# A change to a kernel

A Trainium2 kernel in raw Bass. Each change is traced through the code before it is run; then its result is given, and at the end why.

## The inputs

From the reference program:

~~~python
kernel_name = 'mk_prb_d1_jaxref_r4_de97dd'
_drawn_inputs = setup_inputs
def setup_inputs(seed: int=0):
    np.random.seed(seed)
    _w = jnp.asarray
    def _L0_attn_setup():
        import jax, jax.numpy as jnp
        import numpy as np
        D_IN = 256
        D_OUT = 256
        key = jax.random.key(seed)
        kx, kq, kk, kv = jax.random.split(key, 4)
        B, S = (4, 512)
        scale = 1.0 / np.sqrt(D_IN)
        return {'x': jax.random.normal(kx, (B, S, D_IN), dtype=jnp.float32), 'Wq': jax.random.normal(kq, (D_IN, D_OUT), dtype=jnp.float32) * scale, 'Wk': jax.random.normal(kk, (D_IN, D_OUT), dtype=jnp.float32) * scale, 'Wv': jax.random.normal(kv, (D_IN, D_OUT), dtype=jnp.float32) * scale}
    _L0_attn_in = _L0_attn_setup()
    def _L0_ffn_setup():
        import jax, jax.numpy as jnp
        import numpy as np
        DMODEL = 256
        N_EXPERTS = 16
        EXPERT_SIZE = 64
        K = 4
        key = jax.random.key(seed)
        k1, k2, k3, k4 = jax.random.split(key, 4)
        std_sel = 1.0 / np.sqrt(DMODEL)
        std_val = 1.0 / np.sqrt(N_EXPERTS * EXPERT_SIZE)
        return {'x': jax.random.normal(k1, (4, 512, DMODEL), dtype=jnp.float32), 'expert_sel': jax.random.normal(k2, (N_EXPERTS, DMODEL), dtype=jnp.float32) * std_sel, 'keys': jax.random.normal(k3, (N_EXPERTS, DMODEL, EXPERT_SIZE), dtype=jnp.float32) * std_sel, 'values': jax.random.normal(k4, (N_EXPERTS, EXPERT_SIZE, DMODEL), dtype=jnp.float32) * std_val, 'route_scale': jnp.ones((1,), dtype=jnp.float32)}
    _L0_ffn_in = _L0_ffn_setup()
    _d = {'L0_attn_x': _L0_attn_in['x'], 'L0_attn_Wq': _L0_attn_in['Wq'], 'L0_attn_Wk': _L0_attn_in['Wk'], 'L0_attn_Wv': _L0_attn_in['Wv'], 'L0_ffn_expert_sel': _L0_ffn_in['expert_sel'], 'L0_ffn_keys': _L0_ffn_in['keys'], 'L0_ffn_values': _L0_ffn_in['values'], 'L0_ffn_route_scale': _L0_ffn_in['route_scale']}
    _x0 = _d['L0_attn_x']
    _d['L0_attn_x'] = jax.random.normal(jax.random.fold_in(jax.random.key(seed), 1), (16, 1024, 256), dtype=_x0.dtype)
    del _x0
    return _d
def setup_inputs(seed=0):
    import zlib
    import numpy as np
    out = dict(_drawn_inputs(seed))
    spreads = {}
    factors = {}
    for name, (base, spread) in spreads.items():
        noise = np.random.default_rng([zlib.crc32(name.encode()), seed]).standard_normal(out[name].shape)
        drawn = base * np.exp(spread * noise) if base else spread * noise
        out[name] = jnp.asarray(drawn.astype(out[name].dtype))
    for name, factor in factors.items():
        out[name] = (out[name] * factor).astype(out[name].dtype)
    return out
~~~

## The kernel

This version passes the check below. Lines that stand in the diff are not repeated here, as marked.

~~~python
from contextlib import ExitStack
import concourse.bass as bass
from concourse import mybir
P = 128
F32 = mybir.dt.float32
F32R = mybir.dt.float32r
ALU = mybir.AluOpType
ACT = mybir.ActivationFunctionType
AX = mybir.AxisListType
NB, S, D = 16, 1024, 256
NE, ES, TOPK = 16, 64, 4
HID = NE * ES
DC = D // P
NT = S // P
HC = HID // P
BLK = 256
NBLK = S // BLK
UPB = HC // 2
NU = NBLK * UPB
VW = D + NE
EPS = 1e-5
BIG = 3.0e38
def ring_jobs(prep, rest):
    jobs = []
    for i in range(NT):
        if prep:
# ... lines 27 to 43 stand in the diff
class Period:
# ... lines 45 to 50 stand in the diff
        return self.turn * (2 * each) + (each * self.half + more)
# ... lines 52 to 58 stand in the diff
        return self.at(N1 - 1, N0 - 1 + self.index_no_gate(job) + 1)
# ... lines 60 to 66 stand in the diff
    def __init__(self):
        self.turn, self.half, self.last, self.par = 0, -1, False, 1
# ... lines 69 to 89 stand in the diff
            return ctx.enter_context(nc.sbuf_tensor(name, shape, dt))
        def psum(name, shape):
            return ctx.enter_context(nc.psum_tensor(name, shape, F32))
        def sem(name):
            return ctx.enter_context(nc.semaphore(name))
        a_hi, a_lo = (sb(f"a_{s}", [P, DC, D], F32R) for s in ("hi", "lo"))
        wv_hi, wv_lo = (sb(f"wv_{s}", [P, DC, VW], F32R) for s in ("hi", "lo"))
        up_hi, up_lo = (sb(f"up_{s}", [P, DC, HID], F32R) for s in ("hi", "lo"))
        dn_hi, dn_lo = (sb(f"dn_{s}", [P, HC, D], F32R) for s in ("hi", "lo"))
        xbuf = sb("xbuf", [P, 2, NT, D])
        xn = sb("xn", [P, NT, D])
        xt_hi, xt_lo = (sb(f"xt_{s}", [P, 2, DC, S], F32R) for s in ("hi", "lo"))
        q_hi, q_lo = (sb(f"q_{s}", [P, DC, S], F32R) for s in ("hi", "lo"))
        v_hi, v_lo = (sb(f"v_{s}", [P, NT, D], F32R) for s in ("hi", "lo"))
        prob = sb("prob", [P, S])
        pt_hi, pt_lo = (sb(f"pt_{s}", [P, NT, P], F32R) for s in ("hi", "lo"))
        hid = sb("hid", [P, 2, 2, BLK])
        h_hi, h_lo = (sb(f"h_{s}", [P, 2, 2, BLK], F32R) for s in ("hi", "lo"))
        gates = sb("gates", [P, NBLK, HC, BLK])
        ident = sb("ident", [P, P])
        mask = sb("mask", [P, P])
        stats = sb("stats", [P, NT, 6])
        meanvar = sb("meanvar", [P, NT, 2])
        vareps = sb("vareps", [P, NT])
        minus_half = sb("minus_half", [P, NT])
        rstd = sb("rstd", [P, NT])
        neg_max = sb("neg_max", [P, NT])
        row_sum = sb("row_sum", [P, NT])
        row_inv = sb("row_inv", [P, NT])
        e_logit = sb("e_logit", [P, NT, NE])
        e_plus = sb("e_plus", [P, NT, NE])
        sel_prob = sb("sel_prob", [P, NT, NE + 4])
        top8 = sb("top8", [P, NT, 8])
        others = sb("others", [P, NT, NE + 4])
        chosen = sb("chosen", [P, NT, NE])
# ... lines 125 to 132 stand in the diff
        cut = [0]
        def stage(n):
            cut[0] += n
            return raw[:, cut[0] - n:cut[0]]
        wqt_raw = stage(DC * D).rearrange("p (c n) -> p c n", c=DC)
        wkt_raw = stage(DC * D).rearrange("p (c n) -> p c n", c=DC)
        a_raw = stage(DC * D)
        wvs_raw = stage(DC * VW)
# ... lines 141 to 152 stand in the diff
        dn_in = sem("dn_in")
        const_in = sem("const_in")
        consts_set = sem("consts_set")
        a_full = sem("a_full")
# ... lines 157 to 162 stand in the diff
        rstd_ready = sem("rstd_ready")
        xn_ready = sem("xn_ready")
        ring_full = sem("ring_full")
        ring_hi = sem("ring_hi")
        ring_free = sem("ring_free")
        scores_full = sem("scores_full")
        diag_masked = sem("diag_masked")
        max_ready = sem("max_ready")
        exp_done = sem("exp_done")
        inv_ready = sem("inv_ready")
        pv_full = sem("pv_full")
        up_full = sem("up_full")
        h_ready = sem("h_ready")
        h_high = sem("h_high")
        h_low = sem("h_low")
        acc_full = sem("acc_full")
        x_updates = sem("x_updates")
        choice = sem("choice")
        gates_ready = sem("gates_ready")
        scratch_in = sem("scratch_in")
# ... lines 183 to 189 stand in the diff
            return view[bass.ds(n, 1)].rearrange("b p t d -> p (b t) d")
        block = ctx.enter_context(nc.Block())
        def periods(engine, body):
            with engine.Fori(0, NB // 2 - 1) as turn:
                body(Period(turn, 0))
                body(Period(turn, 1))
            body(Period(NB // 2 - 1, 0))
            body(Period(NB // 2 - 1, 1, last=True))
# ... lines 198 to 215 stand in the diff
                                                                       k * BLK:(k + 1) * BLK]
                    sp.dma_start(gates[half * ES:(half + 1) * ES, k],
# ... lines 218 to 247 stand in the diff
                store(3)
            periods(sp, period)
# ... lines 250 to 277 stand in the diff
                act.wait_ge(ring_full, q.filled(job))
# ... lines 279 to 285 stand in the diff
                    ins = copy(pt_hi[:, 4 * j:4 * j + n].rearrange("p a b -> p (a b)"), bank[:, 0:n * P])
                elif kind == "V":
                    t = job[1]
                    copy(v_hi[:, t], bank[:, 0:D])
# ... lines 290 to 309 stand in the diff
                    n, banks = key_split(i)
                    act.wait_ge(max_ready, q.at(NT, i + 1))
                    nc.scalar.activation(prob[:, 0:n * banks].rearrange("p (a b) -> p a b", a=banks),
                                         ps_s[:, 0:banks, 0:n], ACT.Exp, bias=neg_max[:, i:i + 1],
                                         accum_out=row_sum[:, i:i + 1]).then_inc(exp_done, 1)
                    round_unit(q, i)
                    if not q.last:
                        for j in T_AT.get(i, []):
                            round_job(q, ("T", j))
                    for j in range(i // 4 + 1):
                        round_job(q, ("PT", i, j))
                round_unit(q, 8)
                for s in q.tail:
                    if s[0] == "U":
                        round_unit(q, s[1])
                    elif s[0] != "G":
                        round_job(q, s)
            periods(act, period)
        @block.vector
        def _(dve):
            dve.sem_inc(h_ready, 2)
            dve.sem_inc(x_updates, 1)
# ... lines 332 to 361 stand in the diff
                    lo = pt_lo[:, 4 * j:4 * j + n].rearrange("p a b -> p (a b)")
                    hi = pt_hi[:, 4 * j:4 * j + n].rearrange("p a b -> p (a b)")
                    src = bank[:, 0:n * P]
                elif kind == "V":
                    t = job[1]
                    lo, src, hi = v_lo[:, t], bank[:, 0:D], v_hi[:, t]
# ... lines 368 to 374 stand in the diff
                dve.wait_ge(up_full, q.at(NU, u + 1))
                if u % UPB == 0:
                    dve.wait_ge(gates_in[k], q.at(32, 32))
                nc.vector.scalar_tensor_tensor(
                    out=hid[:, u % 2].rearrange("p a b -> p (a b)"),
                    in0=ps_u[u % 2][:].rearrange("p a b -> p (a b)"), scalar=0.0,
                    in1=gates[:, k, c:c + 2].rearrange("p a b -> p (a b)"),
                    op0=ALU.max, op1=ALU.mult).then_inc(h_ready, 1)
            def unit_low(q, u):
                dve.wait_ge(h_high, q.at(NU, u + 1))
                nc.vector.tensor_tensor(h_lo[:, u % 2], hid[:, u % 2], h_hi[:, u % 2].bitcast(F32),
                                        ALU.subtract).then_inc(h_low, 1)
            def add_experts(q, k):
                dve.wait_ge(acc_full, q.at(NBLK, k + 1))
                dve.wait_ge(x_updates, q.update(("moe", k)) - 1)
                xs = xbuf[:, q.par, 2 * k:2 * k + 2]
                nc.vector.tensor_tensor(xs, ps_acc[:], xs, ALU.add).then_inc(x_updates, 1)
            def add_attention(q, i):
                dve.wait_ge(exp_done, q.at(NT, 1 + i + 1))
                nc.vector.reciprocal(row_inv[:, i:i + 1], row_sum[:, i:i + 1]).then_inc(inv_ready, 1)
                dve.wait_ge(inv_ready, q.at(NT, i + 1))
                dve.wait_ge(pv_full, q.at(NT, i + 1))
                dve.wait_ge(x_updates, q.update(("attn", i)) - 1)
                xs = xbuf[:, q.par, i]
                nc.vector.scalar_tensor_tensor(out=xs, in0=ps_pv[:, 0:D], scalar=row_inv[:, i:i + 1],
                                               in1=xs, op0=ALU.mult, op1=ALU.add).then_inc(x_updates, 1)
            def row_max(q, i):
                n, banks = key_split(i)
                dve.wait_ge(scores_full, q.at(NT, i + 1))
                diag = ps_s[:, banks - 1, n - P:n]
                nc.vector.tensor_tensor(diag, diag, mask[:], ALU.min).then_inc(diag_masked, 1)
                dve.wait_ge(diag_masked, q.at(NT, i + 1))
# ... lines 407 to 413 stand in the diff
                    wait_apart(dve, choice, q.at(N_CHOICE, N_CHOICE + done[0]), passed)
# ... lines 415 to 459 stand in the diff
                        statistics(q, STATS_AT[i])
                    unit_low(q, i)
                    if i == 4:
                        add_experts(q, 0)
                    if not q.last:
                        for j in T_AT.get(i, []):
                            take_low(q, ("T", j))
                    if i:
                        add_attention(q, i - 1)
                    for j in range(i // 4 + 1):
                        take_low(q, ("PT", i, j))
                gated(q, 8)
                unit_low(q, 8)
                add_experts(q, 1)
                add_attention(q, 7)
# ... lines 475 to 485 stand in the diff
            periods(dve, period)
        @block.tensor
        def _(pe):
            def three(out_ap, pairs):
                n = len(pairs)
                for m, (s_hi, s_lo, m_hi, m_lo) in enumerate(pairs):
                    nc.tensor.matmul(out_ap, s_hi, m_hi, start=(m == 0), stop=False)
                    nc.tensor.matmul(out_ap, s_hi, m_lo, start=False, stop=False)
                    ins = nc.tensor.matmul(out_ap, s_lo, m_hi, start=False, stop=(m == n - 1))
                return ins
# ... lines 496 to 502 stand in the diff
                    pe.wait_ge(xn_ready, q.at(NT, NT + 2 * j + 2))
                    for c in range(DC):
                        for t in range(2):
                            ins = nc.tensor.transpose(bank[:, c * BLK + t * P:c * BLK + (t + 1) * P],
                                                      xn[:, 2 * j + t, c * P:(c + 1) * P], ident[:])
                elif kind == "PT":
                    i, j = job[1:]
                    pe.wait_ge(exp_done, q.at(NT, 1 + i + 1))
                    for m in range(min(4, i + 1 - 4 * j)):
                        kt = 4 * j + m
                        ins = nc.tensor.transpose(bank[:, m * P:(m + 1) * P],
# ... lines 514 to 532 stand in the diff
                pe.wait_ge(exp_done, q.at(NT, 1 + i))
                n, banks = key_split(i)
                qs = slice(i * P, (i + 1) * P)
                for b in range(banks):
                    ks = slice(b * n, b * n + max(n, 256))
                    ins = three(ps_s[:, b, 0:max(n, 256)],
                                [(q_hi[:, c, qs], q_lo[:, c, qs],
                                  xt_hi[:, q.par, c, ks], xt_lo[:, q.par, c, ks]) for c in range(DC)])
                ins.then_inc(scores_full, 1)
            def attend(q, i):
                pe.wait_ge(ring_free, q.filled(("PT", i, i // 4)))
                pe.wait_ge(x_updates, q.update(("attn", i - 1)) if i else q.at(NUPD, 1))
                three(ps_pv[:, 0:D], [(pt_hi[:, kt], pt_lo[:, kt], v_hi[:, kt], v_lo[:, kt])
                                      for kt in range(i + 1)]).then_inc(pv_full, 1)
            def up(q, u):
                pe.wait_ge(h_ready, q.at(NU, u + 1))
                tok = slice(u // UPB * BLK, (u // UPB + 1) * BLK)
                for m in range(2):
                    hc = 2 * (u % UPB) + m
                    hs = slice(hc * P, (hc + 1) * P)
                    ins = three(ps_u[u % 2][:, m], [(up_hi[:, c, hs], up_lo[:, c, hs],
                                                     xt_hi[:, q.par, c, tok], xt_lo[:, q.par, c, tok])
                                                    for c in range(DC)])
                ins.then_inc(up_full, 1)
            def down(q, u):
                k = u // UPB
                pe.wait_ge(h_low, q.at(NU, u + 1))
                if u % UPB == 0:
                    pe.wait_ge(x_updates, q.update(("moe", k - 1)) if k else q.at(NUPD, 1))
                for m in range(2):
                    hc = 2 * (u % UPB) + m
                    for t in range(2):
                        ts = slice(t * P, (t + 1) * P)
                        first = u % UPB == 0 and m == 0 and t == 0
                        final = u % UPB == UPB - 1 and m == 1
                        hi, lo = h_hi[:, u % 2, m, ts], h_lo[:, u % 2, m, ts]
                        nc.tensor.matmul(ps_acc[:, t], hi, dn_hi[:, hc], start=first, stop=False,
                                         skip_group_check=True)
                        nc.tensor.matmul(ps_acc[:, t], hi, dn_lo[:, hc], start=False, stop=False,
                                         skip_group_check=True)
                        ins = nc.tensor.matmul(ps_acc[:, t], lo, dn_hi[:, hc], start=False, stop=final,
                                               skip_group_check=True)
                if u % UPB == UPB - 1:
                    ins.then_inc(acc_full, 1)
            def unit(q, u):
                up(q, u)
                if u:
                    down(q, u - 1)
# ... lines 581 to 598 stand in the diff
                    if not q.last:
                        for j in T_AT.get(i, []):
                            ring(q, ("T", j))
                    if i:
                        attend(q, i - 1)
                    for j in range(i // 4 + 1):
                        ring(q, ("PT", i, j))
                unit(q, 8)
                attend(q, 7)
                for s in q.tail:
                    if s[0] == "U":
                        unit(q, s[1])
                    else:
                        ring(q, s)
                down(q, NU - 1)
            periods(pe, period)
def kernel(**inputs):
    import numpy as np
    import concourse.bacc as bacc
    from concourse.bass_utils import run_bass_kernel_spmd
    def laid(name):
        return np.asarray(inputs[name])
    arrays = {
        "x": laid("L0_attn_x"),
        "wqt": laid("L0_attn_Wq").T,
        "wkt": laid("L0_attn_Wk").T,
        "wvs": np.concatenate([laid("L0_attn_Wv"), laid("L0_ffn_expert_sel").T], axis=1),
        "keys": laid("L0_ffn_keys").transpose(1, 0, 2).reshape(D, HID),
        "values": laid("L0_ffn_values").reshape(HID, D),
        "route": laid("L0_ffn_route_scale").reshape(1, 1),
        "ident": np.eye(P, dtype=np.float32),
        "mask": np.where(np.tri(P, dtype=bool), np.float32(BIG), np.float32(-BIG)),
    }
    arrays = {k: np.ascontiguousarray(a) for k, a in arrays.items()}
    nc = bacc.Bacc("TRN2", target_bir_lowering=False, num_devices=1)
    args = [nc.dram_tensor(f"in_{k}", a.shape, mybir.dt.from_np(a.dtype), kind="ExternalInput").ap()
            for k, a in arrays.items()]
    out = nc.dram_tensor("out_0", (NB, S, D), F32, kind="ExternalOutput").ap()
    build(nc, *args, out)
    r = run_bass_kernel_spmd(nc, [{f"in_{k}": a for k, a in arrays.items()}], core_ids=[0])
    return r.results[0]["out_0"]
~~~

## The check

Each version is built for the chip and then run in the instruction-level simulator with its race detector on. The run must end, and the outputs must be finite and agree with the reference within bounds. A version can fail by a data race, a semaphore race, a deadlock, NaN or inf, wrong values, a read of memory that it has not written, or a refusal by the build. The simulator fills memory that was never written with NaN and refuses most reads of bytes that still belong to an earlier tile.

## Change 1, to the kernel above

~~~diff
--- before.py
+++ after.py
@@ -27,17 +27,35 @@
             jobs += [("T", j) for j in T_AT.get(i, [])]
         jobs += [("PT", i, j) for j in range(i // 4 + 1)]
     return jobs + [s for s in rest if s[0] in "VQG"]
-T_AT = {6: [0, 1], 7: [2, 3]}
-STATS_AT = {2: [0, 1], 3: [2, 3], 4: [4, 5], 5: [6, 7]}
-TAIL = ([("V", t) for t in range(4)] + [("U", 9)] + [("V", t) for t in range(4, 8)]
-        + [("U", 10), ("U", 11), ("Q", 0), ("U", 12), ("G",), ("Q", 1), ("U", 13), ("U", 14),
-           ("U", 15), ("Q", 2), ("Q", 3)])
+STATS_AT = {0: [0, 1], 1: [2, 3], 2: [4, 5], 3: [6, 7]}
+NORM_AT = {4: [0, 1, 2], 5: [3, 4, 5], 6: [6, 7]}
+T_AT = {4: [0], 5: [1], 6: [2], 7: [3]}
+TAIL = [("V", t) for t in range(NT)]
+TAIL += [("U", 9), ("Q", 0), ("U", 10), ("Q", 1), ("U", 11), ("U", 12), ("Q", 2), ("G",), ("U", 13),
+         ("U", 14), ("U", 15), ("Q", 3)]
+CHOOSE_AT = (9, 10, 11, 12)
+HALF = NT // 2
+EARLY = 6
 TAIL_LAST = [("U", u) for u in range(9, NU)]
-START_JOBS = ([("T", j) for j in range(4)] + [("V", t) for t in range(NT)]
-              + [("Q", j) for j in range(4)] + [("G",)])
+START_JOBS = [("T", 0), ("T", 1), ("V", 0), ("V", 1), ("T", 2), ("V", 2), ("V", 3), ("T", 3), ("V", 4),
+              ("V", 5), ("V", 6), ("V", 7), ("Q", 0), ("Q", 1), ("Q", 2), ("G",), ("Q", 3)]
 JOBS = ring_jobs(True, TAIL)
 JOBS_LAST = ring_jobs(False, TAIL_LAST)
 N0, N1 = len(START_JOBS), len(JOBS)
+AFTER_Q1 = N1 - 1 - JOBS.index(("Q", 1))
+assert AFTER_Q1 == N0 - 1 - START_JOBS.index(("Q", 1))
+def ring_banks(jobs):
+    banks, need, attn, rest = [], [], 0, 0
+    for job in jobs:
+        if job[0] in "VQG" or jobs is START_JOBS:
+            banks.append(0 if job == ("Q", 3) else (2, 3, 0, 1)[rest % 4])
+            rest += 1
+        else:
+            banks.append(attn % 2)
+            attn += 1
+        before = [n for n, b in enumerate(banks[:-1]) if b == banks[-1]]
+        need.append(before[-1] + 1 if before else None)
+    return banks, need
 UPDATES = [("attn", 0), ("attn", 1), ("attn", 2), ("moe", 0), ("attn", 3), ("attn", 4), ("attn", 5),
            ("attn", 6), ("moe", 1), ("attn", 7), ("moe", 2), ("moe", 3)]
 NUPD = len(UPDATES)
@@ -45,6 +63,7 @@
     def __init__(self, turn, half, last=False):
         self.turn, self.half, self.last = turn, half, last
         self.par = half
+        self.looped = not isinstance(turn, int)
         self.jobs = JOBS_LAST if last else JOBS
         self.tail = TAIL_LAST if last else TAIL
     def at(self, each, more):
@@ -52,7 +71,7 @@
     def row(self, ahead=0):
         return self.at(1, ahead)
     def bank(self, job):
-        return (N0 + N1 * self.half + self.jobs.index(job)) % 2
+        return ring_banks(self.jobs)[0][self.jobs.index(job)]
     def filled(self, job):
         return self.at(N1, N0 + self.jobs.index(job) + 1)
     def rounded(self, job):
@@ -60,7 +79,7 @@
     def index_no_gate(self, job):
         return [j for j in self.jobs if j[0] != "G"].index(job)
     def reusable(self, job):
-        return self.at(N1, N0 + self.jobs.index(job) - 1)
+        return self.at(N1, N0 + (ring_banks(self.jobs)[1][self.jobs.index(job)] or 0))
     def update(self, u):
         return self.at(NUPD, 1 + UPDATES.index(u) + 1)
 class Start(Period):
@@ -69,21 +88,19 @@
         self.jobs, self.tail = START_JOBS, []
     def at(self, each, more):
         return each * self.half + more
-    def bank(self, job):
-        return self.jobs.index(job) % 2
     def filled(self, job):
         return self.jobs.index(job) + 1
     def rounded(self, job):
         return self.index_no_gate(job) + 1
     def reusable(self, job):
-        return self.jobs.index(job) - 1
+        return ring_banks(self.jobs)[1][self.jobs.index(job)]
 def wait_apart(engine, sem, value, passed):
     engine.wait_ge(sem, value)
     engine.sem_inc(passed, 1)
 def key_split(i):
     ext = (i + 1) * P
     return (ext, 1) if ext <= 512 else (ext // 2, 2)
-def build(nc, x, wqt, wkt, wvs, keys, values, route, ident_in, mask_in, out):
+def build(nc, x, wqt, wkt, wvs, keys, values, route, ident_dram, mask_dram, out):
     ctx = ExitStack()
     with ctx:
         def sb(name, shape, dt=F32):
@@ -125,8 +142,7 @@
         gate_sum = sb("gate_sum", [P, NT])
         gate_max = sb("gate_max", [P, NT])
         gate_inv = sb("gate_inv", [P, NT])
-        gate_scale = sb("gate_scale", [P, NT])
-        gate_tok = sb("gate_tok", [P, NT, NE])
+        gate_tok = sb("gate_tok", [P, NE, NT])
         gate_t = sb("gate_t", [P, P])
         route_sb = sb("route_sb", [P, 1])
         raw = gates[:].rearrange("p a b c -> p (a b c)")
@@ -141,12 +157,14 @@
         up_raw = stage(DC * HID)
         dn_raw = stage(HC * D)
         ps_s = psum("ps_s", [P, 2, 512])
-        ps_ring = [psum(f"ps_ring{i}", [P, 512]) for i in range(2)]
+        ps_ring = [psum(f"ps_ring{i}", [P, 512])[:] for i in range(2)] + [ps_s[:, i] for i in range(2)]
         ps_pv = psum("ps_pv", [P, 512])
         ps_acc = psum("ps_acc", [P, 2, D])
         ps_u = [psum(f"ps_u{i}", [P, 2, BLK]) for i in range(2)]
         gate_dram = nc.dram_tensor("gate_scratch", (NE, S), F32, kind="Internal").ap()
-        x_in = sem("x_in")
+        x_early = sem("x_early")
+        x_late = sem("x_late")
+        ident_in = sem("ident_in")
         wq_in = sem("wq_in")
         wv_in = sem("wv_in")
         up_in = sem("up_in")
@@ -157,6 +175,8 @@
         a_scaled = sem("a_scaled")
         w_hi = sem("w_hi")
         w_lo = sem("w_lo")
+        experts_hi = sem("experts_hi")
+        experts_lo = sem("experts_lo")
         stats_done = sem("stats_done")
         aggr_done = sem("aggr_done")
         var_ready = sem("var_ready")
@@ -183,7 +203,7 @@
         gates_in = [sem(f"gates_in{k}") for k in range(NBLK)]
         stored = sem("stored")
         passed = sem("passed")
-        N_CHOICE = 10
+        N_CHOICE = 9
         rows = x.rearrange("b (t p) d -> b p t d", p=P)
         out_rows = out.rearrange("b (t p) d -> b p t d", p=P)
         def one_row(view, n):
@@ -198,18 +218,24 @@
         @block.sync
         def _(sp):
             sp.sem_inc(stored, 1)
-            sp.dma_start(xbuf[:, 0], one_row(rows, 0)).then_inc(x_in, 16)
+            def load(n, buf, tiles, into):
+                sp.dma_start(xbuf[:, buf, tiles], one_row(rows, n)[:, tiles]).then_inc(into, 16)
+            early, late = slice(0, EARLY), slice(EARLY, NT)
+            load(0, 0, early, x_early)
+            load(0, 0, late, x_late)
+            sp.dma_start(ident[:], ident_dram).then_inc(ident_in, 16)
+            sp.dma_start(wvs_raw.rearrange("p (c n) -> p c n", c=DC),
+                         wvs.rearrange("(c p) n -> p c n", p=P)).then_inc(wv_in, 16)
             sp.dma_start(wqt_raw, wqt.rearrange("(c p) n -> p c n", p=P)).then_inc(wq_in, 16)
             sp.dma_start(wkt_raw, wkt.rearrange("(c p) n -> p c n", p=P)).then_inc(wq_in, 16)
-            sp.dma_start(ident[:], ident_in).then_inc(const_in, 16)
-            sp.dma_start(mask[:], mask_in).then_inc(const_in, 16)
+            sp.dma_start(mask[:], mask_dram).then_inc(const_in, 16)
             sp.dma_start(route_sb[:], route.to_broadcast([P, 1])).then_inc(const_in, 16)
-            sp.dma_start(wvs_raw.rearrange("p (c n) -> p c n", c=DC),
-                         wvs.rearrange("(c p) n -> p c n", p=P)).then_inc(wv_in, 16)
             sp.dma_start(up_raw.rearrange("p (c n) -> p c n", c=DC),
                          keys.rearrange("(c p) n -> p c n", p=P)).then_inc(up_in, 16)
             sp.dma_start(dn_raw.rearrange("p (c n) -> p c n", c=HC),
                          values.rearrange("(c p) n -> p c n", p=P)).then_inc(dn_in, 16)
+            sp.wait_ge(var_ready, 2)
+            load(1, 1, early, x_early)
             def spread_gates(q, k):
                 for half in range(2):
                     src = gate_dram.rearrange("(c h) s -> h c s", h=2)[half:half + 1, :,
@@ -218,30 +244,31 @@
                                  src.to_broadcast([ES, HC, BLK])).then_inc(gates_in[k], 16)
             def write_gates(q):
                 sp.wait_ge(ring_free, q.filled(("G",)))
-                for t in range(NT):
-                    sp.dma_start(gate_dram[:, t * P:(t + 1) * P],
-                                 gate_t[t * NE:(t + 1) * NE, :]).then_inc(scratch_in, 16)
+                sp.dma_start(gate_dram.rearrange("e (t s) -> (e t) s", t=NT), gate_t[:]).then_inc(scratch_in, 16)
             start = Start()
             write_gates(start)
-            sp.wait_ge(w_lo, 4)
-            sp.wait_ge(scratch_in, 16 * NT)
+            sp.wait_ge(experts_lo, 2)
+            sp.wait_ge(scratch_in, 16)
             for k in range(NBLK):
                 spread_gates(start, k)
             def period(q):
                 if not q.last:
                     sp.wait_ge(stored, q.at(16 * NBLK, 1))
-                    sp.dma_start(xbuf[:, 1 - q.par], one_row(rows, q.row(1))).then_inc(x_in, 16)
+                    load(q.row(1), 1 - q.par, late, x_late)
                 def store(k):
-                    sp.wait_ge(x_updates, q.update(("moe", k)))
+                    wait_apart(sp, x_updates, q.update(("moe", k)), passed)
                     sp.dma_start(one_row(out_rows, q.row())[:, 2 * k:2 * k + 2],
                                  xbuf[:, q.par, 2 * k:2 * k + 2]).then_inc(stored, 16)
                 for k in range(3):
                     store(k)
+                if q.looped:
+                    wait_apart(sp, stored, q.at(16 * NBLK, 16 * (NBLK - 1) + 1), passed)
+                    load(q.row(2), q.par, early, x_early)
                 if not q.last:
                     for k in range(NBLK):
                         wait_apart(sp, gates_in[k], q.at(32, 32), passed)
                     write_gates(q)
-                    wait_apart(sp, scratch_in, q.at(16 * NT, 32 * NT), passed)
+                    wait_apart(sp, scratch_in, q.at(16, 32), passed)
                     for k in range(NBLK):
                         sp.wait_ge(h_ready, q.at(NU, 2 + UPB * (k + 1)))
                         spread_gates(q, k)
@@ -250,28 +277,24 @@
             sp.wait_ge(stored, 16 * NBLK * NB + 1)
         @block.gpsimd
         def _(pool):
-            def normalise(q):
-                n = q.at(1, 2)
-                pool.wait_ge(var_ready, n)
-                nc.gpsimd.tensor_tensor(rstd[:], vareps[:], minus_half[:], ALU.pow).then_inc(rstd_ready, 1)
-                wait_apart(pool, rstd_ready, n, passed)
-                for t in range(NT):
-                    nc.gpsimd.tensor_scalar(xn[:, t], xbuf[:, 1 - q.par, t], meanvar[:, t, 0:1],
-                                            rstd[:, t:t + 1], ALU.subtract, ALU.mult).then_inc(xn_ready, 1)
-            normalise(Start())
-            periods(pool, lambda q: None if q.last else normalise(q))
+            def inverse_deviation(q):
+                for h in range(2):
+                    half = slice(h * HALF, (h + 1) * HALF)
+                    pool.wait_ge(var_ready, q.at(2, 2 + h + 1))
+                    nc.gpsimd.tensor_tensor(rstd[:, half], vareps[:, half], minus_half[:, half],
+                                            ALU.pow).then_inc(rstd_ready, 1)
+            inverse_deviation(Start())
+            for n, (lo, src, hi) in enumerate(((up_lo, up_raw, up_hi), (dn_lo, dn_raw, dn_hi))):
+                pool.wait_ge(experts_hi, n + 1)
+                nc.gpsimd.tensor_tensor(lo[:].rearrange("p a b -> p (a b)"), src,
+                                        hi[:].rearrange("p a b -> p (a b)").bitcast(F32),
+                                        ALU.subtract).then_inc(experts_lo, 1)
+            periods(pool, lambda q: None if q.last else inverse_deviation(q))
         @block.scalar
         def _(act):
             act.sem_inc(exp_done, 1)
             def copy(to, of):
                 return nc.scalar.activation(to, of, ACT.Copy)
-            act.wait_ge(a_full, 1)
-            nc.scalar.activation(a_raw, ps_u[0][:].rearrange("p a b -> p (a b)"), ACT.Copy,
-                                 scale=D ** -0.5).then_inc(a_scaled, 1)
-            act.wait_ge(a_scaled, 1)
-            copy(a_hi[:].rearrange("p a b -> p (a b)"), a_raw).then_inc(w_hi, 1)
-            act.wait_ge(wv_in, 16)
-            copy(wv_hi[:].rearrange("p a b -> p (a b)"), wvs_raw).then_inc(w_hi, 1)
             def round_job(q, job):
                 kind, bank = job[0], ps_ring[q.bank(job)]
                 to = 1 - q.par
@@ -279,7 +302,7 @@
                 if kind == "T":
                     j = job[1]
                     ins = copy(xt_hi[:, to, :, j * BLK:(j + 1) * BLK],
-                               bank[:].rearrange("p (c s) -> p c s", c=DC))
+                               bank.rearrange("p (c s) -> p c s", c=DC))
                 elif kind == "PT":
                     i, j = job[1:]
                     n = min(4, i + 1 - 4 * j)
@@ -290,20 +313,27 @@
                     ins = nc.scalar.activation(e_logit[:, t], bank[:, D:VW], ACT.Exp, scale=-1.0)
                 else:
                     o, s = job[1] % 2, job[1] // 2
-                    ins = copy(q_hi[:, o, s * 512:(s + 1) * 512], bank[:])
+                    ins = copy(q_hi[:, o, s * 512:(s + 1) * 512], bank)
                 ins.then_inc(ring_hi, 1)
             def round_unit(q, u):
                 act.wait_ge(h_ready, q.at(NU, 2 + u + 1))
                 copy(h_hi[:, u % 2], hid[:, u % 2]).then_inc(h_high, 1)
             start = Start()
-            for job in START_JOBS[:4]:
-                round_job(start, job)
-            act.wait_ge(up_in, 16)
-            copy(up_hi[:].rearrange("p a b -> p (a b)"), up_raw).then_inc(w_hi, 1)
-            act.wait_ge(dn_in, 16)
-            copy(dn_hi[:].rearrange("p a b -> p (a b)"), dn_raw).then_inc(w_hi, 1)
-            for job in START_JOBS[4:]:
-                if job[0] != "G":
+            flat = lambda a: a[:].rearrange("p a b -> p (a b)")
+            act.wait_ge(wv_in, 16)
+            copy(flat(wv_hi), wvs_raw).then_inc(w_hi, 1)
+            act.wait_ge(a_full, 1)
+            nc.scalar.activation(a_raw, flat(ps_u[0]), ACT.Copy, scale=D ** -0.5).then_inc(a_scaled, 1)
+            act.wait_ge(a_scaled, 1)
+            copy(flat(a_hi), a_raw).then_inc(w_hi, 1)
+            for job in START_JOBS:
+                if job == ("V", 0):
+                    act.wait_ge(up_in, 16)
+                    copy(flat(up_hi), up_raw).then_inc(experts_hi, 1)
+                if job == ("V", 4):
+                    act.wait_ge(dn_in, 16)
+                    copy(flat(dn_hi), dn_raw).then_inc(experts_hi, 1)
+                if job != ("G",):
                     round_job(start, job)
             def period(q):
                 for i in range(NT):
@@ -332,30 +362,39 @@
             nc.vector.memset(minus_half[:], -0.5)
             nc.vector.memset(sel_prob[:, :, NE:NE + 4], -1.0).then_inc(consts_set, 1)
             def statistics(q, tiles):
-                dve.wait_ge(x_in, q.at(16, 32))
+                dve.wait_ge(x_early if tiles[0] < EARLY else x_late, q.at(16, 32))
+                if tiles[0] < EARLY <= tiles[-1]:
+                    dve.wait_ge(x_late, q.at(16, 32))
                 for t in tiles:
                     nc.vector.bn_stats(stats[:, t], xbuf[:, 1 - q.par, t]).then_inc(stats_done, 1)
                 for t in tiles:
                     wait_apart(dve, stats_done, q.at(NT, NT + t + 1), passed)
                     nc.vector.bn_aggr(meanvar[:, t], stats[:, t]).then_inc(aggr_done, 1)
-                if NT - 1 in tiles:
-                    dve.wait_ge(aggr_done, q.at(NT, 2 * NT))
-                    nc.vector.tensor_scalar(vareps[:], meanvar[:, :, 1], EPS, None,
-                                            ALU.add).then_inc(var_ready, 1)
+                    if t % HALF == HALF - 1:
+                        half = slice(t + 1 - HALF, t + 1)
+                        dve.wait_ge(aggr_done, q.at(NT, NT + t + 1))
+                        nc.vector.tensor_scalar(vareps[:, half], meanvar[:, half, 1], EPS, None,
+                                                ALU.add).then_inc(var_ready, 1)
+            def normalise(q, tiles):
+                for t in tiles:
+                    if t == tiles[0] or t == HALF:
+                        dve.wait_ge(rstd_ready, q.at(2, 2 + t // HALF + 1))
+                    nc.vector.tensor_scalar(xn[:, t], xbuf[:, 1 - q.par, t], meanvar[:, t, 0:1],
+                                            rstd[:, t:t + 1], ALU.subtract, ALU.mult).then_inc(xn_ready, 1)
             def take_low(q, job):
                 kind, bank = job[0], ps_ring[q.bank(job)]
                 to = 1 - q.par
                 if kind == "G":
                     dve.wait_ge(ring_full, q.filled(job))
                     if not isinstance(q, Start):
-                        dve.wait_ge(scratch_in, q.at(16 * NT, 16 * NT))
+                        dve.wait_ge(scratch_in, q.at(16, 16))
                     nc.vector.tensor_copy(gate_t[:], bank[:, 0:P]).then_inc(ring_free, 1)
                     return
                 dve.wait_ge(ring_hi, q.rounded(job))
                 if kind == "T":
                     j = job[1]
                     at = (slice(None), to, slice(None), slice(j * BLK, (j + 1) * BLK))
-                    lo, src, hi = xt_lo[at], bank[:].rearrange("p (c s) -> p c s", c=DC), xt_hi[at]
+                    lo, src, hi = xt_lo[at], bank.rearrange("p (c s) -> p c s", c=DC), xt_hi[at]
                 elif kind == "PT":
                     i, j = job[1:]
                     n = min(4, i + 1 - 4 * j)
@@ -368,7 +407,7 @@
                 else:
                     o, s = job[1] % 2, job[1] // 2
                     at = (slice(None), o, slice(s * 512, (s + 1) * 512))
-                    lo, src, hi = q_lo[at], bank[:], q_hi[at]
+                    lo, src, hi = q_lo[at], bank, q_hi[at]
                 nc.vector.tensor_tensor(lo, src, hi.bitcast(F32), ALU.subtract).then_inc(ring_free, 1)
             def gated(q, u):
                 k, c = u // UPB, 2 * (u % UPB)
@@ -407,7 +446,7 @@
                 nc.vector.tensor_reduce(neg_max[:, i:i + 1], ps_s[:, 0:banks, 0:n], AX.XY, ALU.max,
                                         negate=True).then_inc(max_ready, 1)
             def choose(q, part):
-                done = [0 if part == 0 else 3]
+                done = [(0, 2, 4, 5)[part]]
                 def link(ins):
                     done[0] += 1
                     ins.then_inc(choice, 1)
@@ -415,45 +454,50 @@
                 if part == 0:
                     link(nc.vector.tensor_scalar(e_plus[:], e_logit[:], 1.0, None, ALU.add))
                     link(nc.vector.reciprocal(sel_prob[:, :, 0:NE], e_plus[:]))
+                elif part == 1:
                     for t in range(NT):
                         ins = nc.vector.max(top8[:, t], sel_prob[:, t, 0:NE])
                     link(ins)
-                    return
-                link(nc.vector.memset(top8[:, :, TOPK:8], -1.0))
-                for t in range(NT):
-                    ins = nc.vector.match_replace(out=others[:, t], in_to_replace=top8[:, t],
-                                                  in_values=sel_prob[:, t], imm_value=0.0)
-                link(ins)
-                link(nc.vector.tensor_tensor(chosen[:], sel_prob[:, :, 0:NE], others[:, :, 0:NE],
-                                             ALU.subtract))
-                link(nc.vector.tensor_reduce(gate_sum[:], chosen[:], AX.X, ALU.add))
-                link(nc.vector.tensor_scalar(gate_max[:], gate_sum[:], 1e-9, None, ALU.max))
-                link(nc.vector.reciprocal(gate_inv[:], gate_max[:]))
-                link(nc.vector.tensor_scalar(gate_scale[:], gate_inv[:], route_sb[:, 0:1], None, ALU.mult))
-                nc.vector.tensor_tensor(gate_tok[:], chosen[:],
-                                        gate_scale[:].unsqueeze(2).to_broadcast([P, NT, NE]),
-                                        ALU.mult).then_inc(gates_ready, 1)
+                    link(nc.vector.memset(top8[:, :, TOPK:8], -1.0))
+                elif part == 2:
+                    for t in range(NT):
+                        ins = nc.vector.match_replace(out=others[:, t], in_to_replace=top8[:, t],
+                                                      in_values=sel_prob[:, t], imm_value=0.0)
+                    link(ins)
+                else:
+                    link(nc.vector.tensor_tensor(chosen[:], sel_prob[:, :, 0:NE], others[:, :, 0:NE],
+                                                 ALU.subtract))
+                    link(nc.vector.tensor_reduce(gate_sum[:], chosen[:], AX.X, ALU.add))
+                    link(nc.vector.tensor_scalar(gate_max[:], gate_sum[:], 1e-9, None, ALU.max))
+                    link(nc.vector.reciprocal(gate_inv[:], gate_max[:]))
+                    nc.vector.scalar_tensor_tensor(
+                        out=gate_tok[:].rearrange("p e t -> p t e"), in0=chosen[:],
+                        scalar=route_sb[:, 0:1], in1=gate_inv[:].unsqueeze(2).to_broadcast([P, NT, NE]),
+                        op0=ALU.mult, op1=ALU.mult).then_inc(gates_ready, 1)
             def weight_low(n, lo, src, hi):
                 dve.wait_ge(w_hi, n)
                 nc.vector.tensor_tensor(lo, src, hi.bitcast(F32), ALU.subtract).then_inc(w_lo, 1)
             start = Start()
-            statistics(start, range(NT))
             flat = lambda a: a[:].rearrange("p a b -> p (a b)")
-            weight_low(1, flat(a_lo), a_raw, flat(a_hi))
-            weight_low(2, flat(wv_lo), wvs_raw, flat(wv_hi))
-            for job in START_JOBS[:4]:
-                take_low(start, job)
-            weight_low(3, flat(up_lo), up_raw, flat(up_hi))
-            weight_low(4, flat(dn_lo), dn_raw, flat(dn_hi))
-            dve.wait_ge(const_in, 48)
+            statistics(start, range(HALF))
+            statistics(start, range(HALF, NT))
+            weight_low(1, flat(wv_lo), wvs_raw, flat(wv_hi))
+            normalise(start, range(NT))
+            weight_low(2, flat(a_lo), a_raw, flat(a_hi))
+            dve.wait_ge(const_in, 32)
             dve.wait_ge(consts_set, 1)
-            for job in START_JOBS[4:]:
-                if job == ("G",):
+            for job in START_JOBS:
+                if job == ("Q", 0):
                     choose(start, 0)
                     choose(start, 1)
+                    choose(start, 2)
+                if job == ("Q", 1):
+                    choose(start, 3)
                 take_low(start, job)
             def period(q):
                 for i in range(NT):
+                    if not q.last and i in NORM_AT:
+                        normalise(q, NORM_AT[i])
                     row_max(q, i)
                     gated(q, i)
                     if not q.last and i in STATS_AT:
@@ -475,11 +519,11 @@
                 for s in q.tail:
                     if s[0] == "U":
                         gated(q, s[1])
+                        if not q.last and s[1] in CHOOSE_AT:
+                            choose(q, CHOOSE_AT.index(s[1]))
                         unit_low(q, s[1])
                         if s[1] == 12:
                             add_experts(q, 2)
-                        if not q.last and s[1] in (10, 11):
-                            choose(q, s[1] - 10)
                     else:
                         take_low(q, s)
                 add_experts(q, 3)
@@ -496,7 +540,7 @@
             def ring(q, job):
                 kind, bank = job[0], ps_ring[q.bank(job)]
                 to = 1 - q.par
-                if not (isinstance(q, Start) and q.jobs.index(job) < 2):
+                if q.reusable(job) is not None:
                     pe.wait_ge(ring_free, q.reusable(job))
                 if kind == "T":
                     j = job[1]
@@ -514,19 +558,18 @@
                                                   prob[:, kt * P:(kt + 1) * P], ident[:])
                 elif kind == "V":
                     t = job[1]
-                    if t == 0:
-                        pe.wait_ge(ring_free, q.filled(("T", 3)))
+                    pe.wait_ge(ring_free, q.filled(("T", t // 2)))
                     tok = slice(t * P, (t + 1) * P)
                     ins = three(bank[:, 0:VW], [(xt_hi[:, to, c, tok], xt_lo[:, to, c, tok],
                                                  wv_hi[:, c], wv_lo[:, c]) for c in range(DC)])
                 elif kind == "Q":
                     o, s = job[1] % 2, job[1] // 2
                     och, tok = slice(o * P, (o + 1) * P), slice(s * 512, (s + 1) * 512)
-                    ins = three(bank[:], [(a_hi[:, c, och], a_lo[:, c, och],
+                    ins = three(bank, [(a_hi[:, c, och], a_lo[:, c, och],
                                            xt_hi[:, to, c, tok], xt_lo[:, to, c, tok]) for c in range(DC)])
                 else:
                     pe.wait_ge(gates_ready, q.at(1, 2))
-                    ins = nc.tensor.transpose(bank[:, 0:P], gate_tok[:].rearrange("p t e -> p (t e)"),
+                    ins = nc.tensor.transpose(bank[:, 0:P], gate_tok[:].rearrange("p e t -> p (e t)"),
                                               ident[:])
                 ins.then_inc(ring_full, 1)
             def scores(q, i):
@@ -581,18 +624,20 @@
             pe.wait_ge(wq_in, 32)
             for o in range(DC):
                 for c in range(DC):
-                    ins = nc.tensor.matmul(ps_u[0][:, o], wqt_raw[:, c, o * P:(o + 1) * P], wkt_raw[:, c],
-                                           start=(c == 0), stop=(c == DC - 1))
+                    ins = nc.tensor.matmul(ps_u[0][:, o], wqt_raw[:, c, o * P:(o + 1) * P],
+                                           wkt_raw[:, c], start=(c == 0), stop=(c == DC - 1))
             ins.then_inc(a_full, 1)
-            pe.wait_ge(const_in, 48)
+            pe.wait_ge(ident_in, 16)
             start = Start()
             for job in START_JOBS:
                 if job == ("V", 0):
+                    pe.wait_ge(w_lo, 1)
+                if job == ("Q", 0):
                     pe.wait_ge(w_lo, 2)
                 ring(start, job)
-            pe.wait_ge(w_lo, 4)
+            pe.wait_ge(experts_lo, 2)
             def period(q):
-                pe.wait_ge(ring_free, q.at(N1, N0))
+                pe.wait_ge(ring_free, q.at(N1, N0 - AFTER_Q1))
                 for i in range(NT):
                     scores(q, i)
                     unit(q, i)
~~~

### Trace

1. Hunks in order.
 - Job tables: new `STATS_AT`, `NORM_AT`, `T_AT`, `TAIL`, `START_JOBS`; `ring_banks` gives each job a bank 0 to 3 and its predecessor on that bank.
 - `Period`/`Start`: `bank` and `reusable` use it; `looped` is new.
 - Memory: `gate_tok` becomes [P, NE, NT]; banks 2 and 3 of `ps_ring` are the halves of `ps_s`.
 - Semaphores: `x_in` splits into `x_early`/`x_late`; `ident_in`, `experts_hi`, `experts_lo` are new; `N_CHOICE` is 9.
 - SP: split x loads, an early prefetch of row+2, one scratch DMA.
 - Pool: `rstd` by halves, then the low parts of up and dn.
 - ACT: new start order.
 - DVE: statistics by halves, `normalise`, `choose` in four parts.
 - PE: finer waits, and period entry at `N0 - AFTER_Q1`.

2. Start banks: T0 2, T1 3, V0 0, V1 1, T2 2, V2 3, V3 0, T3 1, V4 2, V5 3, V6 0, V7 1, Q0 2, Q1 3, Q2 0, G 1, Q3 0 (forced). N0 = 17 and Q1 is index 13, so `AFTER_Q1` = 3. In JOBS the non-attention end is V0..V7, Q0, Q1, Q2, G, Q3, again 3 after Q1, so the assert holds. Names resolve, since "PT" and "T" are not substrings of "VQG".

3. Does a bank get rewritten before it is freed? The need is predecessor index + 1, compared with `ring_free`, which DVE raises once per job in list order, G included. T2 on bank 2 waits for 1, V2 on bank 3 for 2, Q3 on bank 0 for Q2's 15. In a period a first use gives `or 0`, so the wait is N0 + N1*p: every earlier job freed. Job order on PE, ACT and DVE agrees: T before PT in each i, then the tail.

4. Can V0 of a tail write `ps_s[:, 0]` while scores(7) is still read? Before it PE ran `ring(q, ("PT", 7, j))`, whose `pe.wait_ge(exp_done, q.at(NT, 1 + i + 1))` covers the Exp of i = 7; that Exp had waited on `max_ready`, so DVE had finished the bank as well.

5. Reverse direction: scores(0) of the next period writes `ps_s` after `ring_free >= N0 - 3 + N1*p`, which is Q1 freed. Jobs after Q1 are Q2, G, Q3 on banks 0, 1, 0, outside `ps_s`. Scores 0 to 3 read q columns 0 to 511, written by Q0 and Q1 (s = 0). Scores(4) needs Q2 and Q3; PT(0,0) has by then waited for all N0 + N1*p on the same PE queue.

6. V reads `xt` of T(t//2) after `pe.wait_ge(ring_free, q.filled(("T", t // 2)))`. Q follows V7, hence T3. In the start, V0 follows `w_lo` 1 (wv is now first) and Q0 follows `w_lo` 2 (a); DVE and ACT use the same numbering. `pe.wait_ge(experts_lo, 2)` covers up and dn, and `experts_hi` leads into it.

7. x loads. `x_early`: row 0 gives 16; row 1 is issued after `var_ready` 2, giving 32. Start statistics wait for at(16,32) with half = -1, which is 16. Period 0 waits for 32. Period p loads row p+2, bringing the count to 16(p+3), which period p+1 waits for. `looped` covers periods 0 to 13, so the last row is 15; period 14 waits for 256 = 16 loads. `x_late` follows the same count with row p+1 at period start. Two loads never share a semaphore in flight unseen: DVE waits for row p+1 at i = 0, before the moe 2 update that lets SP issue row p+2.

8. Does the prefetch overwrite live tiles of `xbuf[q.par]`? It covers tiles 0 to 5, exactly stores 0 to 2. Its wait is 64p + 49, and only three stores of that period have been issued, so all 48 increments are needed. A partial count from a fourth store cannot fill it, the case the Trainium skill's DMA page (DMA: Bandwidth & Descriptors) warns about when transfers share a semaphore. Tiles 6 and 7 are loaded next period after 64(p+1) + 1.

9. Statistics: [4..7] at start waits on both semaphores; period pairs sit on one side of 6. `var_ready` is 2 per period and Pool waits at(2, 2+h+1): 1, 2, then 3, 4. `normalise` tiles [3,4,5] wait half 0 at t = 3 and half 1 at t = 4. T0..T3 at i = 4..7 need tiles up to 1, 3, 5, 7; done by then are 2, 5, 7, 7. No cycle here.

10. Can Pool overwrite `rstd` while `normalise` still reads it, or DVE overwrite `xn` under a transpose? Next-period statistics on DVE follow `take_low` of T, which waits on `ring_hi`, behind `ring_full`, behind the transpose, behind `xn_ready`. That chain contains the completed reads; `var_ready` follows it.

11. `choose`: links are 2 + 2 + 1 + 4 = 9, with starts (0, 2, 4, 5). Part 0 reads `e_logit` after V7's `ring_hi`. The memset of `top8[:, :, 4:8]` follows the linked max. The final instruction computes chosen * route * inverse, all on partition 0 starts, one pointer scalar. G comes after U12 in the tail and after Q1 in the start, so `gates_ready` is reachable.

12. Gate layout: transposing "(e t)" puts e*8+t on partitions; the DRAM view "(e t) s" matches, and dim 0 is the partition. `scratch_in` 16, then 16p + 32; DVE waits 16p + 16 before rewriting `gate_t`.

13. Staging inside `gates`: the spread overwrites raw bytes after `experts_lo` 2 and G's `ring_free`. G follows DVE's reads of `wvs_raw` and `a_raw`, and its PE chain had `w_lo` 2; `a_full` covers wqt and wkt. Pool reads up and dn from SBUF only, as it must.

14. Start deadlock: ACT waits wv, then `a_full`, which needs only `wq_in`; DVE needs `w_hi` 1, Pool's `rstd`, `w_hi` 2; `const_in` is 32 from two DMAs. PE needs `ident_in` and `xn_ready`. In periods SP reaches store 2 through add_experts(2) at U12, then G, then `h_ready` of u = 15. Everything advances.

15. Forecast: no fault met. PSUM stays at eight banks. The riskiest new access is V0 and Q1 in `ps_s`; PT(7)'s `exp_done` wait closes one side and `N0 - AFTER_Q1` the other. The remaining doubt is the omitted lines and builder rules on Pool's F32R output, on which the Trainium skill does not say anything. A pass is expected.

Verdict before the run: it passes the check (chance of passing: 81 in 100).

### Result

The version passed the check.

## Why change 1 passed

A near version failed with a semaphore race:

~~~text
SemaphoreRace: DVE (I-1058) waits for semaphore $100 x_early >= 16, which can be met by SP (I-53) (incremented it to 16) and also by SP (I-63) (incremented it to 32): on hardware the wait may pass after either.
~~~

From that version to this one:

~~~diff
--- before.py
+++ after.py
@@ -235,4 +235,5 @@
             sp.dma_start(dn_raw.rearrange("p (c n) -> p c n", c=HC),
                          values.rearrange("(c p) n -> p c n", p=P)).then_inc(dn_in, 16)
+            sp.wait_ge(var_ready, 2)
             load(1, 1, early, x_early)
             def spread_gates(q, k):
~~~

The fragile place is the early prefetch. `load(0, 0, early, x_early)` and `load(1, 1, early, x_early)` raise the same semaphore by 16 each, and the first statistics wait for only 16. The line `sp.wait_ge(var_ready, 2)` keeps the second load back. DVE raises `var_ready` to 2 at the end of the second call, `statistics(start, range(HALF, NT))`. Tile 4 is below `EARLY`, so that call waits for `x_early` >= 16 too. Both start waits have therefore passed before row 1 is issued.

The near version lacks only that line. Its message says that DVE's wait for `x_early >= 16` can be met by I-53, which raised it to 16, and by I-63, which raised it to 32. By their place in SP's order these are the two early loads: nine DMAs stand between them, as I-54 to I-62 do. The second load's increment is a race because it is ordered neither after the wait nor after the first load's increment, which the wait counts; being later in SP's order does not make it wait for the first load to complete. The Trainium skill's DMA page gives the chip-side hazard: with two DMAs in flight on one semaphore, the later one's engine completions can fill the count before the earlier data has landed.

In the loop the same order comes through data. `load(q.row(2), q.par, early, x_early)` follows store 2, which needs the moe 2 update. DVE makes that at U12, after the period's `x_early` waits at i = 0, 1 and 2.

The trace in hindsight. Step 7 decided it: it has row 1 issued after `var_ready` 2 and, for the loop, DVE's wait ahead of the moe 2 update. It does not spell out that the value covers the second start call's wait as well. Step 15 names omitted lines as a doubt, but every gap marked in the kernel is printed in the diff. The pass settles, for the build and the simulator, step 15's doubt over Pool's F32R output and the use of the halves of `ps_s` as ring banks.

To carry over. When a prefetch is moved earlier and shares a DMA semaphore with the load before it, check that the issuing queue waits for something that follows either the earlier load's completion or every consumer wait on the earlier count, including a second wait for the same value.
